# A change to a kernel

A Trainium2 kernel in raw Bass. Each change is traced through the code before it is run; then its result is given, and at the end why.

## The inputs

From the reference program:

~~~python
kernel_name = 'mk_adj_resnorm_d1_adj_r2_b8f45a'
_drawn_inputs = setup_inputs
def setup_inputs(seed: int=0):
    np.random.seed(seed)
    _w = jnp.asarray
    def _rec_inputs():
        import jax
        import jax.numpy as jnp
        _gk = jax.random.key(seed)
        x = -0.0005146 + 1 * jax.random.normal(jax.random.fold_in(_gk, 1), (8, 1024, 128), jnp.float32)
        _w = (1.0 + jnp.arange(1024, dtype=jnp.float32)) ** (-0.5)
        _w = _w / _w.mean()
        _pij = jnp.clip(0.00390625 * _w[:, None] * _w[None, :], 0.0, 1.0)
        _a = jax.random.uniform(jax.random.fold_in(_gk, 2), (8, 1024, 1024)) < _pij
        adj = _a.astype(jnp.int32)
        return (x, adj)
    x, adj = _rec_inputs()
    def _L0_gnn_setup():
        import jax, jax.numpy as jnp
        import numpy as np
        B, N, C, OUT, S = (4, 1024, 128, 128, 25)
        DENSITY = 0.008
        key = jax.random.key(seed)
        kA, kX, kW = jax.random.split(key, 3)
        A = jax.random.bernoulli(kA, DENSITY, (B, N, N)).astype(jnp.int32)
        X = jax.random.normal(kX, (B, N, C), dtype=jnp.float32)
        W = jax.random.normal(kW, (2 * C, OUT), dtype=jnp.float32) * np.float32(1.0 / np.sqrt(2 * C))
        b = jnp.zeros((OUT,), dtype=jnp.float32)
        return {'A': A, 'X': X, 'W': W, 'b': b}
    _L0_gnn_all = _L0_gnn_setup()
    _L0_gnn_in = {k: v for k, v in _L0_gnn_all.items() if k in ('W', 'b')}
    del _L0_gnn_all
    return {'x': x, 'adj': adj, 'L0_gnn_W': _L0_gnn_in['W'], 'L0_gnn_b': _L0_gnn_in['b']}
def setup_inputs(seed=0):
    import zlib
    import numpy as np
    out = dict(_drawn_inputs(seed))
    spreads = {'L0_gnn_b': (0.0, 0.1)}
    factors = {}
    for name, (base, spread) in spreads.items():
        noise = np.random.default_rng([zlib.crc32(name.encode()), seed]).standard_normal(out[name].shape)
        drawn = base * np.exp(spread * noise) if base else spread * noise
        out[name] = jnp.asarray(drawn.astype(out[name].dtype))
    for name, factor in factors.items():
        out[name] = (out[name] * factor).astype(out[name].dtype)
    return out
~~~

## The kernel

This version passes the check below.

~~~python
from contextlib import ExitStack
import numpy as np
import concourse.bass as bass
from concourse import mybir
ALU = mybir.AluOpType
ACT = mybir.ActivationFunctionType
AX = mybir.AxisListType
F32 = mybir.dt.float32
F16 = mybir.dt.float16
BF16 = mybir.dt.bfloat16
I32 = mybir.dt.int32
U32 = mybir.dt.uint32
P = 128
B, N, C = 8, 1024, 128
S = 25
T = N // P
EPS = 1e-5
BIG = 3.0e38
BITS = 8
G = N // BITS
GB = P // BITS
PK = GB + 1
CLS = S + 2
TABLE = N + 1
FULL = 8
HALF = 6
QUARTER = S - FULL - HALF
N_HALF, N_QUARTER = HALF // 2, (QUARTER + 1) // 4
QUADRANTS = [0, 1, 3, 2]
THIRD = slice(2 * P // 4, 3 * P // 4)
SLOTS = [FULL + N_HALF + N_QUARTER, 7, 5, 4, 3, 3, 2, 1]
LAST_SLOT = {1: (3, 3, 96, 128), 2: (2, 4, 64, 128), 3: (3, 3, 0, 96),
             5: (7, 0, 96, 128), 6: (2, 4, 0, 64), 7: (7, 0, 0, 96)}
ROTATE = [(P - a) % P for a in (LAST_SLOT[t][2] if t in LAST_SLOT else 0 for t in range(T))]
GATHERS = [SLOTS[t] - (t in LAST_SLOT and LAST_SLOT[t][0] != t) for t in range(T)]
FIRST = [sum(GATHERS[:t]) for t in range(T + 1)]
LIMIT = [2.0 * N] * CLS
LIMIT[FULL], LIMIT[FULL + 1], LIMIT[FULL + HALF] = 3 * P // 4, P // 2, P // 4
for _t in range(1, T):
    LIMIT[SLOTS[_t]] = min(LIMIT[SLOTS[_t]], _t * P)
    if _t in LAST_SLOT:
        _a, _b = LAST_SLOT[_t][2:]
        LIMIT[SLOTS[_t] - 1] = min(LIMIT[SLOTS[_t] - 1], _t * P + _b - _a)
V0 = 32
V1 = 8
NV = V0 + (T - 1) * V1
ORDER = list(range(2, T)) + [1]
GROUP = {}
_at = 0
for _t in ORDER:
    GROUP[_t] = _at
    _at += SLOTS[_t]
GROUP[0] = GROUP[1] + 8
NG = GROUP[0] + S
EARLY, LATE = [[1, 2], [3]], [4, 5, 6, 7]
LAST = [[0],[1,2,3],[5,6,7],[4]]
GATHER_ORDER = [0,1,2,3,6,5,7,4]
def sort_groups(n):
    return [(0, 1, 1), (4, 8, 2), (1, 4, 3)] if isinstance(n, int) and n == 0 else [(0, 4, 2), (4, 8, 3)]
SPARE = 5
NF = N_HALF + N_QUARTER
FOLD = NV
def column(t, k):
    return V0 + V1 * (t - 1) + k
def scalar_mask(n):
    if isinstance(n, int) and n < 4:
        return [[], [0, 1, 2, 3], [2, 3], [3]][n]
    return [3]
def signs_before(n):
    if isinstance(n, int) and n < 4:
        return sum(len(scalar_mask(m)) for m in range(n))
    return signs_before(3) + len(scalar_mask(3)) + (n - 4) * len(scalar_mask(n))
CONST = {}
_at = 0
for _name, _w in (("pack", PK), ("before", P), ("ident", P), ("base", G), ("classes", CLS),
                  ("limit", CLS), ("bit", BITS), ("power", BITS), ("offset", B), ("node", T), ("minus_node", T)):
    CONST[_name] = (_at, _at + _w)
    _at += _w
NCONST = _at
def constants():
    c = np.zeros((P, NCONST), np.float32)
    p = np.arange(P)
    def put(name, a):
        c[:, CONST[name][0]:CONST[name][1]] = a
    pack = np.zeros((P, PK), np.float32)
    pack[p, p // BITS] = 2.0 ** (p % BITS)
    pack[:, GB] = 1.0
    put("pack", pack)
    put("before", p[:, None] < p[None, :])
    put("ident", p[:, None] == p[None, :])
    put("base", (G - np.arange(G)) * 2.0 ** BITS)
    put("classes", np.arange(CLS))
    put("limit", np.array(LIMIT))
    put("bit", np.arange(BITS))
    put("power", 2.0 ** np.arange(BITS))
    put("offset", np.arange(B) * TABLE)
    node = np.stack([P * t + (p + ROTATE[t]) % P for t in range(T)], axis=1)
    put("node", node)
    put("minus_node", -node)
    return c
def gnn_kernel(nc, x, x_t, table, adj_t, w, bias, const, out):
    with ExitStack() as ctx:
        def sb(name, shape, dt):
            return ctx.enter_context(nc.sbuf_tensor(name, shape, dt))
        def bank(name):
            return ctx.enter_context(nc.psum_tensor(name, [P, 512], F32))
        def sem(name):
            return ctx.enter_context(nc.semaphore(name))
        cst = sb("cst", [P, NCONST], F32)
        count_i = sb("count_i", [P, N], I32)
        pack = sb("pack", [P, PK], BF16)
        before = sb("before", [P, P], BF16)
        ident = sb("ident", [P, P], F16)
        base = sb("base", [P, G], BF16)
        count = sb("count", [P, N], F16)
        power = sb("power", [P, BITS], I32)
        ones = sb("ones", [P, P], BF16)
        ones_row = sb("ones_row", [1, P], F32)
        eps = sb("eps", [P, 1], F32)
        w_self = sb("w_self", [P, C], F32)
        w_agg = sb("w_agg", [P, C], F32)
        bias_row = sb("bias_row", [1, 4 * C], F32)
        raw = sb("raw", [P, T, N], I32)
        mask = sb("mask", [P, T, N], BF16)
        bits = sb("bits", [P, T, T, PK], BF16)
        high = sb("high", [P, T, G], BF16)
        degree = sb("degree", [P, T], F32)
        cls = sb("cls", [P, T], F32)
        same = sb("same", [P, T, CLS], BF16)
        above = sb("above", [P, T, CLS], BF16)
        picked = sb("picked", [P, T, CLS], F32)
        rank = sb("rank", [P, T], F32)
        rank16 = sb("rank16", [P, T], F16)
        rank_row = sb("rank_row", [P, 2, N], F16)
        low = sb("low", [P, B], F32)
        distance = sb("distance", [P, 2, N], F16)
        n_above = sb("n_above", [P, CLS], F32)
        broken = sb("broken", [P, CLS], F32)
        n_broken = sb("n_broken", [P, 1], F32)
        spare_flag = sb("spare_flag", [P, B], I32)
        floor = sb("floor", [P, B, T], F32)
        perm = sb("perm", [P, T, N], BF16)
        perm_t = sb("perm_t", [P, 2, T, N], BF16)
        keys = sb("keys", [P, T, G], F32)
        keys_left = sb("keys_left", [P, G], F32)
        tops = sb("tops", [P, GROUP[0] + V0], F32)
        tops_i = sb("tops_i", [P, NG], I32)
        tops_8 = sb("tops_8", [P, NG], I32)
        numbered = sb("numbered", [P, NG, BITS], F32)
        set_bits = sb("set_bits", [P, NG, BITS], I32)
        found = sb("found", [P, NG, BITS], F32)
        near = sb("near", [P, NV + NF], F32)
        index = sb("index", [P, 2, NV + NF], U32)
        rows = sb("rows", [P, FIRST[T], C], F32)
        head = sb("head", [P, 7, C], F32)
        agg = sb("agg", [P, T, C], F32)
        rest = sb("rest", [P, T, C], F32)
        part = sb("part", [P, 3, T, C], BF16)
        agg_t = sb("agg_t", [P, N], F32)
        x_in = sb("x_in", [P, T, C], F32)
        xt_in = sb("xt_in", [P, N], F32)
        z = sb("z", [P, T, C], F32)
        stats = sb("stats", [P, T, 6], F32)
        mean_var = sb("mean_var", [P, T, 2], F32)
        std = sb("std", [P, T], F32)
        inv_std = sb("inv_std", [P, T], F32)
        shift = sb("shift", [P, T], F32)
        y = sb("y", [P, T, C], F32)
        sp_keys = sb("sp_keys", [P, G], F32)
        sp_index = sb("sp_index", [P, V0], U32)
        sp_rows = sb("sp_rows", [P, SPARE, C], F32)
        sp_agg = sb("sp_agg", [P, 2, T, C], F32)
        banks = [bank(f"bank{i}") for i in range(8)]
        PER = [3, 3, 2]
        def bits_ps(i):
            return banks[i][:, 0:PER[i] * T * PK].rearrange("p (t j k) -> p t j k", t=PER[i], k=PK)
        rank_ps = banks[3][:, 0:T * CLS].rearrange("p (t d) -> p t d", t=T)
        above_ps = banks[3][:, T * CLS:(T + 1) * CLS]
        aggt_ps = (banks[6], banks[3])
        out_ps = (banks[7], banks[2])
        s_const = sem("constants_loaded")
        s_count = sem("count_made")
        s_weights = sem("weights_loaded")
        s_ready = sem("constants_made")
        s_raw = [sem(f"raw_loaded_{q}") for q in range(4)]
        s_mask = [sem(f"mask_made_{q}") for q in range(4)]
        s_sign = sem("signs_made")
        s_packed = sem("bits_packed")
        s_bits = sem("bits_copied")
        s_high = sem("high_made")
        s_class = sem("classes_made")
        s_ranked = sem("rank_sums_made")
        s_rank = sem("rank_made")
        s_above = sem("above_kept")
        s_row_ps = sem("rank_row_made")
        s_row = sem("rank_row_copied")
        s_perm = sem("perm_made")
        s_sorted = sem("keys_sorted")
        s_keys = sem("keys_copied")
        s_extract = sem("keys_used")
        s_index = sem("index_made")
        s_rows = [sem(f"rows_gathered_{t}") for t in range(T)]
        s_reduced = sem("rows_reduced")
        s_free = [sem(f"rows_free_{t}") for t in range(T)]
        s_agg = sem("agg_made")
        s_hi = sem("hi_made")
        s_rest = sem("rest_made")
        s_mid = sem("mid_made")
        s_lo = sem("lo_made")
        s_permt = sem("perm_t_made")
        s_permt_late = sem("perm_t_of_the_last_two_made")
        s_distance = sem("distance_made")
        s_turned = sem("agg_turned")
        s_aggt = sem("agg_t_copied")
        s_x = sem("x_loaded")
        s_xt = sem("x_t_loaded")
        s_self = sem("x_t_multiplied")
        s_lin = sem("linear_made")
        s_z = sem("z_made")
        s_var = sem("variance_made")
        s_std = sem("std_made")
        s_inv = sem("inverse_std_made")
        s_y = sem("y_made")
        s_y_last = sem("last_half_of_y_made")
        s_out = [sem(f"out_stored_{h}") for h in range(2)]
        s_spidx = sem("spare_index_made")
        s_sprows = sem("spare_rows_gathered")
        s_spfree = sem("spare_rows_free")
        s_step = sem("vector_steps")
        s_spare_step = sem("vector_steps_of_the_spare_path")
        def wait(eng, s, value):
            if not isinstance(value, int) or value > 0:
                eng.wait_ge(s, value)
        block = ctx.enter_context(nc.Block())
        @block.sync
        def _(sp):
            def load_adj(n):
                for q in range(4):
                    wait(sp, s_mask[q], n)
                    sp.dma_start(raw[:, 2 * q:2 * q + 2, :],
                                 adj_t[bass.ds(n, 1), 2 * q * P:(2 * q + 2) * P, :]
                                 .rearrange("a (j p) i -> p (a j) i", p=P)).then_inc(s_raw[q], 16)
            def load_x(n):
                wait(sp, s_self, 2 * n)
                sp.dma_start(xt_in[:, :], x_t[bass.ds(n, 1), :, :].rearrange("a c i -> c (a i)")).then_inc(s_xt, 16)
                wait(sp, s_z, 2 * n)
                sp.dma_start(x_in[:, :, :], x[bass.ds(n, 1), :, :].rearrange("a (t p) c -> p (a t) c", p=P)).then_inc(s_x, 16)
            load_adj(0)
            load_adj(1)
            sp.dma_start(w_self[:, :], w[0:C, :]).then_inc(s_weights, 16)
            sp.dma_start(w_agg[:, :], w[C:2 * C, :]).then_inc(s_weights, 16)
            sp.dma_start(bias_row[:, :], bias).then_inc(s_weights, 16)
            load_adj(2)
            load_x(0)
            load_adj(3)
            with sp.Fori(1, B - 3) as n:
                load_adj(n + 3)
                load_x(n)
            for n in range(B - 3, B):
                load_x(n)
            sp.wait_ge(s_y_last, 1)
            sp.dma_start(out[B - 1:B, 512:1024, :].rearrange("a (t p) c -> p (a t) c", p=P), y[:, 4:8, :]).then_inc(s_out[1], 16)
            sp.wait_ge(s_out[1], 16 * B)
        @block.gpsimd
        def _(pool):
            def gather(dst, idx, done):
                pool.indirect_dma_start(dst, None, table, bass.IndirectOffsetOnAxis(ap=idx, axis=0)).then_inc(done, 16)
            def spare(n):
                flag = pool.value_load(spare_flag[0:1, bass.ds(n, 1)], min_val=0, max_val=CLS)
                with pool.If(flag > 0):
                    with pool.Fori(0, T):
                        pool.wait_ge(s_spidx, 1)
                        pool.sem_clear(s_spidx)
                        for k in range(S):
                            if k % SPARE == 0 and k > 0:
                                pool.wait_ge(s_spfree, 1)
                                pool.sem_clear(s_spfree)
                            gather(sp_rows[:, k % SPARE, :], sp_index[:, k:k + 1], s_sprows)
            def gathers(n, side):
                first = isinstance(n, int) and n == 0
                pool.wait_ge(s_index, 1 if first else 3 * n + 3)
                spare(n)
                for t in GATHER_ORDER:
                    if not isinstance(n, int) or n > 0:
                        pool.wait_ge(s_free[t], 1)
                        pool.sem_clear(s_free[t])
                    if first and t == 1:
                        pool.wait_ge(s_index, 3)
                    columns = (list(range(FULL)) + list(range(FOLD, FOLD + NF)) if t == 0 else
                               [column(t, k) for k in range(GATHERS[t])])
                    for k, col in enumerate(columns):
                        if first and t == 0 and k == FULL:
                            pool.wait_ge(s_index, 2)
                        gather(rows[:, FIRST[t] + k, :], index[:, side, col:col + 1], s_rows[t])
            for t in range(T):
                for a, b, node in ((0, P - ROTATE[t], P * t + ROTATE[t]), (P - ROTATE[t], P, P * t)):
                    if a < b:
                        ins = pool.iota(count_i[:, P * t + a:P * t + b], [[1, b - a]], base=node, channel_multiplier=0)
            ins.then_inc(s_count, 1)
            gathers(0, 0)
            gathers(1, 1)
            with pool.Fori(1, B // 2) as pair:
                gathers(2 * pair, 0)
                gathers(2 * pair + 1, 1)
        @block.tensor
        def _(pe):
            def pack_bits(n):
                if isinstance(n, int) and n == 0:
                    pe.wait_ge(s_ready, 2)
                wait(pe, s_row, n)
                wait(pe, s_class, n)
                wait(pe, s_bits, 3 * n)
                wait(pe, s_z, 2 * (n - 3))
                for j in range(T):
                    if j % 2 == 0:
                        pe.wait_ge(s_mask[j // 2], n + 1)
                    for t in range(T):
                        last = nc.tensor.matmul(bits_ps(t // 3)[:, t % 3, j, :], mask[:, j, t * P:(t + 1) * P],
                                                pack[:, :], start=True, stop=True)
                last.then_inc(s_packed, 1)
            def rank_nodes(n):
                pe.wait_ge(s_class, n + 1)
                wait(pe, s_above, n)
                wait(pe, s_rank, n)
                wait(pe, s_aggt, 2 * (n - 3))
                nc.tensor.matmul(rank_ps[:, :, :], before[:, :], same[:, :, :], start=True, stop=False)
                for t in range(T - 1):
                    nc.tensor.matmul(rank_ps[:, t + 1:, :], ones[:, :],
                                     same[:, t:t + 1, :].to_broadcast([P, T - 1 - t, CLS]), start=False, stop=False)
                for t in range(T):
                    nc.tensor.matmul(rank_ps[:, :, :], ones[:, :], above[:, t:t + 1, :].to_broadcast([P, T, CLS]),
                                     start=False, stop=(t == T - 1))
                for t in range(T):
                    last = nc.tensor.matmul(above_ps, ones[:, :], above[:, t, :], start=(t == 0), stop=(t == T - 1))
                last.then_inc(s_ranked, 1)
            def spread_rank(n):
                pe.wait_ge(s_rank, n + 1)
                pe.wait_ge(s_bits, 3 * (n + 1))
                for t in range(T):
                    last = nc.tensor.matmul(banks[t // 4][:, (t % 4) * P:(t % 4 + 1) * P],
                                            rank16[:, t:t + 1].to_broadcast([P, P]), ident[:, :], start=True, stop=True)
                last.then_inc(s_row_ps, 1)
            def sort_keys(n):
                wait(pe, s_keys, 3 * n)
                pe.wait_ge(s_high, n + 1)
                pe.wait_ge(s_perm, 2 * n + 1)
                counted = 0
                for g, (a, b, upto) in enumerate(sort_groups(n)):
                    if b > 1:
                        pe.wait_ge(s_perm, 2 * n + 2)
                    if g == 2:
                        pe.wait_ge(s_keys, 3 * n + 1)
                    for r in range(a, b):
                        dst = banks[4 + r // 4][:, (r % 4) * G:(r % 4 + 1) * G]
                        for t in range(T):
                            weights = perm[:, t, r * P:(r + 1) * P]
                            nc.tensor.matmul(dst, weights, bits[:, t, :, 0:GB], start=(t == 0), stop=False)
                            last = nc.tensor.matmul(dst, weights, high[:, t, :], start=False, stop=(t == T - 1))
                    last.then_inc(s_sorted, upto - counted)
                    counted = upto
            def turn_agg(n, side, h, newest, tiles=range(T), group=0, complete=True):
                if tiles[0] == 0:
                    if h == 0:
                        if isinstance(n, int) and n >= B - 2:
                            pe.wait_ge(s_permt_late, n + 1 - (B - 2))
                        else:
                            pe.wait_ge(s_permt, T * (n + 1))
                        wait(pe, s_aggt, 2 * n - 1)
                    else:
                        wait(pe, s_aggt, 2 * n)
                        pe.wait_ge(s_rank, newest + 1)
                        pe.wait_ge(s_above, newest + 1)
                if h == 0:
                    pe.wait_ge(s_hi, n + 1 + group)
                    pe.wait_ge(s_mid, n + 1 + group)
                    pe.wait_ge(s_lo, n + 1 + group)
                for r in tiles:
                    turned = perm_t[:, side, r, h * 512:(h + 1) * 512]
                    for k in range(3):
                        last = nc.tensor.matmul(aggt_ps[h][:, :], part[:, k, r, :], turned,
                                                start=(r == 0 and k == 0), stop=(complete and r == tiles[-1] and k == 2))
                if complete:
                    last.then_inc(s_turned, 1)
            def out_tiles(h):
                return [(t, out_ps[h][:, (t % 4) * C:(t % 4 + 1) * C]) for t in range(4 * h, 4 * h + 4)]
            def linear_self(n, h, newest):
                pe.wait_ge(s_xt, 16 * (n + 1))
                wait(pe, s_z, 2 * n + h - 1)
                if h == 1:
                    pe.wait_ge(s_bits, 3 * (newest + 1))
                nc.tensor.matmul(out_ps[h][:, :], ones_row[:, :], bias_row[:, :], start=True, stop=False)
                for t, dst in out_tiles(h):
                    last = nc.tensor.matmul(dst, xt_in[:, t * P:(t + 1) * P], w_self[:, :], start=False, stop=False)
                last.then_inc(s_self, 1)
            def linear_agg(n, h):
                pe.wait_ge(s_aggt, 2 * n + h + 1)
                for t, dst in out_tiles(h):
                    last = nc.tensor.matmul(dst, agg_t[:, t * P:(t + 1) * P], w_agg[:, :], start=False,
                                            stop=(t % 4 == 3))
                last.then_inc(s_lin, 1)
            def keep_warm(products, bank):
                for _ in range(products):
                    nc.tensor.matmul(bank[:, :], ident[:, :], count[:, 0:512], start=True, stop=True)
            def step(n, side, first=False, late=False):
                newest = B - 1 if late else n + 2
                if not late:
                    pack_bits(n + 2)
                if not first:
                    for h in range(2):
                        linear_self(n - 1, h, newest)
                if not late:
                    rank_nodes(n + 2)
                if not first:
                    for h in range(2):
                        turn_agg(n - 1, 1 - side, h, newest)
                if not late:
                    spread_rank(n + 2)
                if not first:
                    for h in range(2):
                        linear_agg(n - 1, h)
                if first:
                    keep_warm(5, banks[7])
                if not late:
                    sort_keys(n + 2)
            pack_bits(0)
            keep_warm(5, banks[7])
            rank_nodes(0)
            keep_warm(4, banks[7])
            spread_rank(0)
            keep_warm(1, banks[7])
            sort_keys(0)
            pack_bits(1)
            rank_nodes(1)
            spread_rank(1)
            keep_warm(6, banks[7])
            sort_keys(1)
            step(0, 0, first=True)
            pe.wait_ge(s_weights, 48)
            step(1, 1)
            with pe.Fori(1, B // 2 - 1) as pair:
                for side in range(2):
                    step(2 * pair + side, side)
            step(B - 2, 0, late=True)
            step(B - 1, 1, late=True)
            for h in range(2):
                linear_self(B - 1, h, B - 1)
            pe.wait_ge(s_keys, 3 * B)
            keep_warm(3, banks[4])
            for g, tiles in enumerate(LAST):
                for h in range(2):
                    turn_agg(B - 1, 1, h, B - 1, tiles, g, g == len(LAST) - 1)
            for h in range(2):
                linear_agg(B - 1, h)
        @block.scalar
        def _(act):
            def copy_bits(n):
                act.wait_ge(s_packed, n + 1)
                wait(act, s_sorted, 3 * n)
                for i in range(3):
                    nc.scalar.copy(bits[:, 3 * i:3 * i + PER[i], :, :], bits_ps(i)).then_inc(s_bits, 1)
            def copy_ranks(n, side):
                act.wait_ge(s_row_ps, n + 1)
                wait(act, s_permt, T * (n - 1))
                for h in range(2):
                    ins = nc.scalar.copy(rank_row[:, side, h * 512:(h + 1) * 512], banks[h][:, :])
                ins.then_inc(s_row, 1)
            def copy_keys(n, groups=None):
                wait(act, s_extract, n)
                groups = groups or sort_groups(n)
                counted = 0 if groups[0][0] == 0 else 1
                for a, b, upto in groups:
                    act.wait_ge(s_sorted, 3 * n + upto)
                    nc.scalar.copy(keys[:, a:b, :].rearrange("p t g -> p (t g)"),
                                   banks[4 + a // 4][:, a % 4 * G:(a % 4 + b - a) * G]).then_inc(s_keys, upto - counted)
                    counted = upto
            def make_mask(n, quarters=None):
                quarters = quarters or scalar_mask(n)
                signs = signs_before(n)
                for q in quarters:
                    act.wait_ge(s_raw[q], 16 * (n + 1))
                    act.wait_ge(s_packed, n)
                    quarter = mask[:, 2 * q:2 * q + 2, :]
                    nc.scalar.activation(quarter, raw[:, 2 * q:2 * q + 2, :], ACT.Sign).then_inc(s_sign, 1)
                    act.wait_ge(s_sign, signs + scalar_mask(n).index(q) + 1)
                    nc.scalar.activation(quarter, quarter, ACT.Square).then_inc(s_mask[q], 1)
            def high_part(n, a=0, b=T, group=0):
                act.wait_ge(s_agg, n + 1 + group)
                wait(act, s_turned, 2 * n)
                nc.scalar.copy(part[:, 0, a:b, :], agg[:, a:b, :]).then_inc(s_hi, 1)
            def middle_part(n, a=0, b=T, group=0):
                act.wait_ge(s_rest, n + 1 + group)
                nc.scalar.copy(part[:, 1, a:b, :], rest[:, a:b, :]).then_inc(s_mid, 1)
            def transpose_perm(n, side, tiles):
                act.wait_ge(s_row, n + 1)
                wait(act, s_turned, 2 * (n - 1))
                for t in tiles:
                    wait(act, s_permt, T * n + t - 1)
                    nc.scalar.activation(distance[:, t % 2, :], rank_row[:, side, :],
                                         ACT.Abs, bias=cst[:, CONST["minus_node"][0] + t:CONST["minus_node"][0] + t + 1]
                                         ).then_inc(s_distance, 1)
                    act.wait_ge(s_distance, T * n + t + 1)
                    nc.scalar.activation(perm_t[:, side, t, :], distance[:, t % 2, :],
                                         ACT.Relu, bias=1.0, scale=-1.0).then_inc(s_permt, 1)
            def copy_turned(n, h):
                act.wait_ge(s_turned, 2 * n + h + 1)
                wait(act, s_lin, 2 * (n - 1) + h + 1)
                nc.scalar.copy(agg_t[:, h * 512:(h + 1) * 512], aggt_ps[h][:, :]).then_inc(s_aggt, 1)
            def root(n, h):
                act.wait_ge(s_var, 2 * n + h + 1)
                nc.scalar.activation(std[:, 4 * h:4 * h + 4], mean_var[:, 4 * h:4 * h + 4, 1], ACT.Sqrt,
                                     bias=eps[:, 0:1]).then_inc(s_std, 1)
            def normalise(n, h):
                act.wait_ge(s_inv, 2 * n + h + 1)
                wait(act, s_out[h], 16 * n)
                for t in range(4 * h, 4 * h + 4):
                    ins = nc.scalar.activation(y[:, t, :], z[:, t, :], ACT.Identity, bias=shift[:, t:t + 1],
                                               scale=inv_std[:, t:t + 1])
                ins.then_inc(s_y, 1)
                act.wait_ge(s_y, 2 * n + h + 1)
                act.dma_start(out[bass.ds(n, 1), h * 512:(h + 1) * 512, :].rearrange("a (t p) c -> p (a t) c", p=P),
                              y[:, 4 * h:4 * h + 4, :]).then_inc(s_out[h], 16)
            def step(n, side, first=False, late=False):
                early = isinstance(n, int) and n < 2
                if not (early or late):
                    make_mask(n + 2)
                if not first:
                    high_part(n - 1)
                if not late:
                    copy_bits(n + 2)
                if not first:
                    middle_part(n - 1)
                if not (isinstance(n, int) and n < 2):
                    for h in range(2):
                        normalise(n - 2, h)
                if not late:
                    transpose_perm(n, side, range(0, 3))
                if not first:
                    copy_turned(n - 1, 0)
                if not late:
                    transpose_perm(n, side, range(3, 5))
                if not first:
                    copy_turned(n - 1, 1)
                if not late:
                    transpose_perm(n, side, range(5, T))
                if not late:
                    copy_ranks(n + 2, side)
                if not first:
                    for h in range(2):
                        root(n - 1, h)
                if first:
                    make_mask(3)
                if not late:
                    copy_keys(n + 2)
            act.dma_start(cst[:, :], const).then_inc(s_const, 16)
            act.wait_ge(s_const, 16)
            nc.scalar.copy(ident[:, :], cst[:, CONST["ident"][0]:CONST["ident"][1]]).then_inc(s_ready, 1)
            copy_bits(0)
            make_mask(1, [0, 1])
            copy_keys(0, sort_groups(0)[:1])
            copy_ranks(0, 0)
            make_mask(1, [2, 3])
            copy_keys(0, sort_groups(0)[1:])
            copy_bits(1)
            copy_ranks(1, 1)
            make_mask(2)
            copy_keys(1)
            step(0, 0, first=True)
            step(1, 1)
            with act.Fori(1, B // 2 - 1) as pair:
                for side in range(2):
                    step(2 * pair + side, side)
            step(B - 2, 0, late=True)
            step(B - 1, 1, late=True)
            for g, tiles in enumerate(LAST):
                high_part(B - 1, tiles[0], tiles[-1] + 1, g)
                middle_part(B - 1, tiles[0], tiles[-1] + 1, g)
                if g in (0, len(LAST) - 1):
                    normalise(B - 2, 0 if g == 0 else 1)
            for h in range(2):
                copy_turned(B - 1, h)
            for h in range(2):
                root(B - 1, h)
            normalise(B - 1, 0)
            act.wait_ge(s_out[0], 16 * B)
        @block.vector
        def _(v):
            def const_of(name):
                return cst[:, CONST[name][0]:CONST[name][1]]
            class Steps:
                def __init__(self, semaphore=s_step):
                    self.done, self.semaphore = 0, semaphore
                def __call__(self, ins):
                    ins.then_inc(self.semaphore, 1)
                    self.done += 1
                    return self.done
                def settle(self, upto=None):
                    v.wait_ge(self.semaphore, self.done if upto is None else upto)
                def end(self):
                    self.settle()
                    v.sem_clear(self.semaphore)
            v.wait_ge(s_const, 16)
            setup = Steps()
            for dst, name in ((pack, "pack"), (before, "before"), (base, "base"), (power, "power")):
                setup(v.tensor_copy(dst[:, :], const_of(name)))
            setup(v.memset(ones[:, :], 1.0))
            setup(v.memset(ones_row[:, :], 1.0))
            setup(v.memset(eps[:, :], EPS))
            v.wait_ge(s_count, 1)
            setup(v.tensor_copy(count[:, :], count_i[:, :]))
            setup.end()
            v.sem_inc(s_ready, 1)
            def reduce_slots(dst, src):
                return v.tensor_reduce(dst, src.rearrange("p k c -> p c k"), AX.X, ALU.max)
            def top_eights(step, src, left, dst, rounds, others=()):
                others = list(others)
                for r in range(rounds):
                    for half in range(1 if r == rounds - 1 else 2):
                        if half == 0:
                            made = step(v.max(out=dst[:, 8 * r:8 * r + 8], in_=src))
                        else:
                            made = step(v.match_replace(out=left, in_to_replace=dst[:, 8 * r:8 * r + 8], in_values=src,
                                                        imm_value=0.0))
                            src = left
                        if others:
                            step.settle(made - 1)
                            step(others.pop(0)())
                        step.settle(made)
                assert not others
            def expand(step, a, b):
                m = b - a
                step.settle()
                step(v.tensor_copy(tops_i[:, a:b], tops[:, a:b]))
                step.settle()
                step(v.tensor_scalar(tops_8[:, a:b], tops_i[:, a:b], BITS - 3, (2 * G - 1) * BITS,
                                     ALU.logical_shift_right, ALU.bitwise_and))
                step(v.tensor_tensor(set_bits[:, a:b, :], tops_i[:, a:b].unsqueeze(2).to_broadcast([P, m, BITS]),
                                     power[:, :].unsqueeze(1).to_broadcast([P, m, BITS]), ALU.bitwise_and))
                step.settle(step.done - 1)
                step(v.tensor_tensor(numbered[:, a:b, :], tops_8[:, a:b].unsqueeze(2).to_broadcast([P, m, BITS]),
                                     const_of("bit").unsqueeze(1).to_broadcast([P, m, BITS]), ALU.subtract))
                step.settle()
                step(v.scalar_tensor_tensor(out=found[:, a:b, :], in0=set_bits[:, a:b, :], scalar=0.0,
                                            in1=numbered[:, a:b, :], op0=ALU.not_equal, op1=ALU.mult))
                step.settle()
            flat = found[:, :, :].rearrange("p v k -> p (v k)")
            flat_0 = flat[:, GROUP[0] * BITS:NG * BITS]
            spare_tiles = v.alloc_register("tiles_through_the_spare_path")
            v.reg_mov(spare_tiles, 0)
            flags = [v.alloc_register(f"spare_flag_{side}") for side in range(2)]
            def load_flag(n, side):
                v.reg_mov(flags[side], v.value_load(spare_flag[0:1, bass.ds(n, 1)], min_val=0, max_val=CLS))
            def broken_limit(side):
                return v.snap(flags[side], min_val=0, max_val=CLS) > 0
            def spare(n, side):
                with v.If(broken_limit(side)):
                    with v.Fori(0, T) as t:
                        before = v.snap(spare_tiles, min_val=0, max_val=B * T - 1)
                        v.reg_add(spare_tiles, spare_tiles, 1)
                        step = Steps(s_spare_step)
                        step(v.tensor_copy(sp_keys[:, :], keys[:, bass.ds(t, 1), :].rearrange("p a g -> p (a g)")))
                        step.settle()
                        top_eights(step, sp_keys[:, :], keys_left[:, :], tops[:, GROUP[0]:], V0 // 8)
                        expand(step, GROUP[0], NG)
                        top_eights(step, flat_0, flat_0, near, V0 // 8)
                        step(v.tensor_scalar(sp_index[:, :], near[:, 0:V0],
                                             const_of("offset")[:, bass.ds(n, 1)], None, ALU.add))
                        step.end()
                        v.sem_inc(s_spidx, 1)
                        step = Steps(s_spare_step)
                        for i in range(S // SPARE):
                            v.wait_ge(s_sprows, before * (16 * S) + 16 * SPARE * (i + 1))
                            step(reduce_slots(head[:, i, :], sp_rows[:, :, :]))
                            step.settle()
                            if i < S // SPARE - 1:
                                v.sem_inc(s_spfree, 1)
                        step(v.tensor_reduce(sp_agg[:, side, bass.ds(t, 1), :].rearrange("p a c -> p (a c)"),
                                             head[:, 0:S // SPARE, :].rearrange("p k c -> p c k"), AX.X, ALU.max))
                        step.end()
            def make_mask(n):
                wait(v, s_packed, n)
                for q in range(4):
                    if q in scalar_mask(n):
                        continue
                    v.wait_ge(s_raw[q], 16 * (n + 1))
                    v.tensor_scalar(mask[:, 2 * q:2 * q + 2, :], raw[:, 2 * q:2 * q + 2, :], 0.0, None,
                                    ALU.not_equal).then_inc(s_mask[q], 1)
            def classify(step, n):
                v.wait_ge(s_bits, 3 * (n + 1))
                step(v.tensor_reduce(degree[:, :], bits[:, :, :, GB], AX.X, ALU.add))
                step.settle()
                step(v.tensor_scalar(cls[:, :], degree[:, :], float(CLS - 1), None, ALU.min))
                step.settle()
                a = cls[:, :].unsqueeze(2).to_broadcast([P, T, CLS])
                b = const_of("classes").unsqueeze(1).to_broadcast([P, T, CLS])
                step(v.tensor_tensor(same[:, :, :], a, b, ALU.is_equal))
                v.tensor_tensor(above[:, :, :], a, b, ALU.is_gt).then_inc(s_class, 1)
                wait(v, s_sorted, 3 * n)
                v.scalar_tensor_tensor(out=high[:, :, :].rearrange("p t (j k) -> p t j k", k=GB),
                                       in0=bits[:, :, :, 0:GB], scalar=0.0,
                                       in1=base[:, :].rearrange("p (j k) -> p j k", k=GB).unsqueeze(1).to_broadcast([P, T, T, GB]),
                                       op0=ALU.is_gt, op1=ALU.mult).then_inc(s_high, 1)
            def make_perm(step, n):
                v.wait_ge(s_ranked, n + 1)
                step(v.tensor_tensor(picked[:, :, :], rank_ps[:, :, :], same[:, :, :], ALU.mult))
                v.tensor_copy(n_above[:, :], above_ps).then_inc(s_above, 1)
                step.settle()
                step(v.tensor_reduce(rank[:, :], picked[:, :, :], AX.X, ALU.add))
                step.settle()
                v.tensor_copy(rank16[:, :], rank[:, :]).then_inc(s_rank, 1)
                pieces = ((0, P), (P, N)) if isinstance(n, int) and n == 0 else ((0, N),)
                for a, b in pieces:
                    for t in range(T):
                        ins = v.tensor_scalar(perm[:, t, a:b], count[:, a:b], rank[:, t:t + 1], None, ALU.is_equal)
                    ins.then_inc(s_perm, 2 // len(pieces))
            def check_limits(step, n):
                v.wait_ge(s_above, n + 1)
                a = step(v.tensor_tensor(broken[:, :], n_above[:, :], const_of("limit"), ALU.is_gt))
                step(v.tensor_scalar(floor[:, bass.ds(n, 1), :].rearrange("p a t -> p (a t)"), const_of("node"),
                                     n_above[:, S:S + 1], -BIG, ALU.is_lt, ALU.mult))
                step.settle(a)
                step(v.tensor_reduce(n_broken[:, :], broken[:, :], AX.X, ALU.add))
                step.settle()
                step(v.tensor_copy(spare_flag[:, bass.ds(n, 1)], n_broken[:, :]))
                step(v.tensor_scalar(low[:, bass.ds(n, 1)], n_broken[:, :], 0.0, -BIG, ALU.is_gt, ALU.mult))
            groups_of = [lambda t=t: v.max(out=tops[:, GROUP[t]:GROUP[t] + 8], in_=keys[:, t, :]) for t in ORDER]
            nodes_of = [lambda t=t: v.max(out=near[:, V0 + V1 * (t - 1):V0 + V1 * t],
                                          in_=flat[:, BITS * GROUP[t]:BITS * (GROUP[t] + SLOTS[t])])
                        for t in range(1, T)]
            def head_groups(step, others):
                top_eights(step, keys[:, 0, :], keys_left[:, :], tops[:, GROUP[0]:], V0 // 8, others)
            def head_nodes(step, others):
                top_eights(step, flat_0, flat_0, near, V0 // 8, others)
            def fold(step):
                a, h = FULL, P // 2
                step(v.tensor_copy(near[0:h, FOLD:FOLD + N_HALF], near[0:h, a:a + HALF:2]))
                step(v.tensor_copy(near[h:P, FOLD:FOLD + N_HALF], near[0:h, a + 1:a + HALF:2]))
                a, h = FULL + HALF, P // 4
                c0, c1 = FOLD + N_HALF, FOLD + NF
                for i, s in enumerate(QUADRANTS):
                    k = (QUARTER - i + 3) // 4
                    step(v.tensor_copy(near[s * h:(s + 1) * h, c0:c0 + k], near[0:h, a + i:a + QUARTER:4]))
                step(v.tensor_copy(near[THIRD, c1 - 1:c1], near[THIRD, FULL:FULL + 1]))
            def share(step):
                step.settle(step.done - 1)
                for t, (host, slot, a, b) in LAST_SLOT.items():
                    if host != t:
                        to, own = column(host, slot), column(t, SLOTS[t] - 1)
                        step(v.tensor_copy(near[a:b, to:to + 1], near[a:b, own:own + 1]))
            def to_index(n, side, a, b):
                return v.tensor_scalar(index[:, side, a:b], near[:, a:b], const_of("offset")[:, bass.ds(n, 1)], None, ALU.add)
            def best_groups(step, n):
                v.wait_ge(s_keys, 3 * (n + 1))
                check_limits(step, n)
                head_groups(step, groups_of)
            def make_index(step, n, side):
                head_nodes(step, nodes_of)
                fold(step)
                share(step)
                step.settle()
                to_index(n, side, 0, NV + NF).then_inc(s_index, 3)
                spare(n, side)
                v.sem_inc(s_extract, 1)
            def first_head_index(step):
                check_limits(step, 0)
                v.wait_ge(s_keys, 1)
                g = GROUP[0]
                step(v.max(out=tops[:, g:g + 8], in_=keys[:, 0, :]))
                expand(step, g, g + 8)
                step(v.max(out=near[:, 0:8], in_=flat_0[:, 0:8 * BITS]))
                step.settle()
                to_index(0, 0, 0, 8).then_inc(s_index, 1)
                head_groups(step, ())
                expand(step, g, NG)
                head_nodes(step, ())
                fold(step)
                step.settle()
                to_index(0, 0, FOLD, FOLD + NF).then_inc(s_index, 1)
                load_flag(0, 0)
            def other_groups(step):
                for work in groups_of:
                    step(work())
                    step.settle()
            def first_other_index(step):
                v.wait_ge(s_keys, 3)
                other_groups(step)
                expand(step, 0, GROUP[0])
                for work in nodes_of:
                    step(work())
                step.settle()
                share(step)
                step.settle()
                to_index(0, 0, V0, NV).then_inc(s_index, 1)
                spare(0, 0)
                v.sem_inc(s_extract, 1)
            def transpose_perm(n, side):
                v.wait_ge(s_row, n + 1)
                v.wait_ge(s_turned, 2 * (n - 1))
                for t in range(T):
                    ins = v.tensor_scalar(perm_t[:, side, t, :], rank_row[:, side, :],
                                          const_of("node")[:, t:t + 1], None, ALU.is_equal)
                ins.then_inc(s_permt_late, 1)
            def reduce_head(step, n):
                wait(v, s_lo, n)
                v.wait_ge(s_rows[0], 16 * SLOTS[0] * (n + 1))
                r0, r1, r2 = FULL, FULL + N_HALF, SLOTS[0]
                assert r2 - r1 == 3
                last = rows[:, r2 - 1, :]
                made = step(v.tensor_tensor(head[:, 3, :], rows[:, r1, :], rows[:, r1 + 1, :], ALU.max))
                step(reduce_slots(head[:, 0, :], rows[:, 0:r0, :]))
                step.settle(made)
                for some in (slice(0, 64), slice(96, 128)):
                    step(v.tensor_tensor(head[some, 3, :], head[some, 3, :], last[some, :], ALU.max))
                made = step(reduce_slots(head[:, 1, :], rows[:, r0:r1, :]))
                step.settle(made - 1)
                step(v.tensor_tensor(agg[THIRD, 0, :], head[THIRD, 0, :], last[THIRD, :], ALU.max))
                for i in range(1, 4):
                    step(v.tensor_copy(head[0:32, 3 + i, :], head[32 * i:32 * i + 32, 3, :]))
                step.settle(made)
                step(v.tensor_copy(head[0:64, 2, :], head[64:128, 1, :]))
                step(v.tensor_copy(agg[96:128, 0, :], head[96:128, 0, :]))
                step.settle(step.done - 1)
                v.sem_inc(s_free[0], 1)
                step(reduce_slots(agg[32:64, 0, :], head[32:64, 0:3, :]))
                step(reduce_slots(agg[0:32, 0, :], head[0:32, :, :]))
            def reduce_tiles(step, n, tiles):
                made = {}
                for t in tiles:
                    v.wait_ge(s_rows[t], 16 * GATHERS[t] * (n + 1))
                    whole = SLOTS[t] - (t in LAST_SLOT)
                    src = rows[:, FIRST[t]:FIRST[t] + whole, :]
                    if whole > 1:
                        made[t] = step(reduce_slots(agg[:, t, :], src))
                    elif whole == 1:
                        made[t] = step(v.tensor_copy(agg[:, t, :], src[:, 0, :]))
                    else:
                        a, b = LAST_SLOT[t][2:]
                        step(v.tensor_copy(agg[a:b, t, :], rows[a:b, FIRST[t], :]))
                        step(v.memset(agg[b:P, t, :], 0.0))
                for t, (host, slot, a, b) in LAST_SLOT.items():
                    if max(t, host) in tiles and SLOTS[t] > 1:
                        step.settle(made.get(t))
                        step(v.tensor_tensor(agg[a:b, t, :], agg[a:b, t, :], rows[a:b, FIRST[host] + slot, :], ALU.max))
            def free_rows(step, tiles):
                step.settle()
                for t in tiles:
                    v.sem_inc(s_free[t], 1)
            def finish_agg(step, n, side, a=0, b=T):
                with v.If(broken_limit(side)):
                    step.settle()
                    spare_step = Steps(s_spare_step)
                    for t in range(a, b):
                        spare_step(v.tensor_scalar(agg[:, t, :], sp_agg[:, side, t, :], floor[:, bass.ds(n, 1), t], None,
                                                   ALU.max))
                    spare_step.end()
                    v.sem_inc(s_agg, 1)
                with v.Else():
                    step.settle()
                    v.sem_inc(s_agg, 1)
            def split_rest(n, a=0, b=T, group=0):
                v.wait_ge(s_hi, n + 1 + group)
                pieces = [(floor[:, bass.ds(n, 1), 0], 0, 1)] if a == 0 else []
                if b > 1:
                    pieces.append((low[:, bass.ds(n, 1)], max(a, 1), b))
                for scalar, i, j in pieces:
                    ins = v.scalar_tensor_tensor(out=rest[:, i:j, :], in0=agg[:, i:j, :], scalar=scalar,
                                                 in1=part[:, 0, i:j, :], op0=ALU.max, op1=ALU.subtract)
                ins.then_inc(s_rest, 1)
            def split_low(n, a=0, b=T, group=0):
                v.wait_ge(s_mid, n + 1 + group)
                v.tensor_tensor(part[:, 2, a:b, :], rest[:, a:b, :], part[:, 1, a:b, :], ALU.subtract).then_inc(s_lo, 1)
            def layer_norm(step, n, h):
                tiles = range(4 * h, 4 * h + 4)
                v.wait_ge(s_x, 16 * (n + 1))
                v.wait_ge(s_lin, 2 * n + h + 1)
                wait(v, s_y, 2 * (n - 1) + h + 1)
                v.scalar_tensor_tensor(out=z[:, 4 * h:4 * h + 4, :], in0=out_ps[h][:, :].rearrange("p (t c) -> p t c", c=C),
                                       scalar=0.0, in1=x_in[:, 4 * h:4 * h + 4, :],
                                       op0=ALU.max, op1=ALU.add).then_inc(s_z, 1)
                v.wait_ge(s_z, 2 * n + h + 1)
                for t in tiles:
                    step(v.bn_stats(stats[:, t, :], z[:, t, :]))
                step.settle()
                for t in tiles:
                    ins = v.bn_aggr(mean_var[:, t, :], stats[:, t, :])
                ins.then_inc(s_var, 1)
            def invert(step, n, halves):
                for h in halves:
                    v.wait_ge(s_std, 2 * n + h + 1)
                    step(v.reciprocal(inv_std[:, 4 * h:4 * h + 4], std[:, 4 * h:4 * h + 4]))
                step.settle()
                for h in halves:
                    v.scalar_tensor_tensor(out=shift[:, 4 * h:4 * h + 4], in0=mean_var[:, 4 * h:4 * h + 4, 0], scalar=-1.0,
                                           in1=inv_std[:, 4 * h:4 * h + 4], op0=ALU.mult, op1=ALU.mult).then_inc(s_inv, 1)
            def step_of(step, n, side, first=False, late=False, last=False):
                if not late:
                    make_mask(n + 2)
                if not first:
                    reduce_tiles(step, n - 1, LATE)
                    finish_agg(step, n - 1, 1 - side)
                    free_rows(step, [2] + LATE)
                if first:
                    reduce_head(step, n)
                if not last:
                    if not first:
                        best_groups(step, n + 1)
                    else:
                        v.wait_ge(s_keys, 3 * (n + 1) + 2)
                        check_limits(step, n + 1)
                        head_groups(step, ())
                        v.wait_ge(s_keys, 3 * (n + 2))
                        other_groups(step)
                        load_flag(n + 1, 1 - side)
                        expand(step, 0, NG)
                        make_index(step, n + 1, 1 - side)
                if not first:
                    split_rest(n - 1)
                if not late:
                    classify(step, n + 2)
                if not first:
                    split_low(n - 1)
                    if not last:
                        expand(step, 0, NG)
                if not late:
                    make_perm(step, n + 2)
                if not first:
                    if not last:
                        load_flag(n + 1, 1 - side)
                        make_index(step, n + 1, 1 - side)
                    reduce_head(step, n)
                if late:
                    transpose_perm(n, side)
                if not first:
                    layer_norm(step, n - 1, 0)
                reduce_tiles(step, n, EARLY[0])
                if not first:
                    layer_norm(step, n - 1, 1)
                free_rows(step, [1])
                if not last:
                    reduce_tiles(step, n, EARLY[1])
                    free_rows(step, EARLY[1])
                if not first:
                    invert(step, n - 1, range(2))
            step = Steps()
            make_mask(0)
            classify(step, 0)
            make_perm(step, 0)
            first_head_index(step)
            classify(step, 1)
            first_other_index(step)
            make_perm(step, 1)
            step_of(step, 0, 0, first=True)
            step_of(step, 1, 1)
            step.end()
            with v.Fori(1, B // 2 - 1) as pair:
                step = Steps()
                for side in range(2):
                    step_of(step, 2 * pair + side, side)
                step.end()
            step = Steps()
            step_of(step, B - 2, 0, late=True)
            step_of(step, B - 1, 1, late=True, last=True)
            for g, tiles in enumerate(LAST):
                a, b = tiles[0], tiles[-1] + 1
                reduce_tiles(step, B - 1, [t for t in tiles if t > 2])
                finish_agg(step, B - 1, 1, a, b)
                split_rest(B - 1, a, b, g)
                split_low(B - 1, a, b, g)
            for h in range(2):
                layer_norm(step, B - 1, h)
            for h in range(2):
                invert(step, B - 1, [h])
            v.wait_ge(s_inv, 2 * B)
            v.wait_ge(s_out[1], 16 * (B - 1))
            for t in range(T // 2, T):
                ins = v.tensor_scalar(y[:, t, :], z[:, t, :], inv_std[:, t:t + 1], shift[:, t:t + 1], ALU.mult, ALU.add)
            ins.then_inc(s_y_last, 1)
            step.end()
_INS = ["x", "x_t", "table", "adj_t", "w", "bias", "const"]
def kernel(x, adj, L0_gnn_W, L0_gnn_b):
    import concourse.bacc as _bacc
    from concourse.bass_utils import run_bass_kernel_spmd as _run
    x = np.ascontiguousarray(x)
    arrays = {
        "x": x,
        "x_t": np.ascontiguousarray(x.transpose(0, 2, 1)),
        "table": np.concatenate([np.zeros((B, 1, C), x.dtype), x[:, ::-1]], axis=1).reshape(B * TABLE, C),
        "adj_t": np.ascontiguousarray(np.asarray(adj).transpose(0, 2, 1)),
        "w": np.ascontiguousarray(L0_gnn_W),
        "bias": np.tile(np.asarray(L0_gnn_b).reshape(1, C), (1, 4)),
        "const": constants(),
    }
    nc = _bacc.Bacc("TRN2", target_bir_lowering=False, num_devices=1)
    args = [nc.dram_tensor(f"in_{k}", arrays[k].shape, mybir.dt.from_np(arrays[k].dtype), kind="ExternalInput").ap()
            for k in _INS]
    out = nc.dram_tensor("out_0", (B, N, C), F32, kind="ExternalOutput").ap()
    gnn_kernel(nc, *args, out)
    r = _run(nc, [{f"in_{k}": arrays[k] for k in _INS}], core_ids=[0])
    return r.results[0]["out_0"]
~~~

## The check

Each version is built for the chip and then run in the instruction-level simulator with its race detector on. The run must end, and the outputs must be finite and agree with the reference within bounds. A version can fail by a data race, a semaphore race, a deadlock, NaN or inf, wrong values, a read of memory that it has not written, or a refusal by the build. The simulator fills memory that was never written with NaN and refuses most reads of bytes that still belong to an earlier tile.

## Change 1, to the kernel above

~~~diff
--- before.py
+++ after.py
@@ -53,8 +53,8 @@
 GROUP[0] = GROUP[1] + 8
 NG = GROUP[0] + S
 EARLY, LATE = [[1, 2], [3]], [4, 5, 6, 7]
-LAST = [[0],[1,2,3],[5,6,7],[4]]
-GATHER_ORDER = [0,1,2,3,6,5,7,4]
+LAST = [[0],[4],[5,6,7],[1,2,3]]
+GATHER_ORDER = [0,4,5,7,6,2,1,3]
 def sort_groups(n):
     return [(0, 1, 1), (4, 8, 2), (1, 4, 3)] if isinstance(n, int) and n == 0 else [(0, 4, 2), (4, 8, 3)]
 SPARE = 5
~~~

### Trace

1. The diff has one hunk with two lines. `LAST` keeps [0] first but moves [4] to group 1 and [1,2,3] to group 3; [5,6,7] stays at group 2. It sets the order of the final batch in PE, ScalarE and VectorE, touching `agg`, `rest`, `part`, banks 6 and 3, and `s_agg`, `s_hi`, `s_rest`, `s_mid`, `s_lo`. `GATHER_ORDER` goes from 0,1,2,3,6,5,7,4 to 0,4,5,7,6,2,1,3. It sets the order in which gpsimd waits on `s_free[t]`, reads `index` and fills `rows`.

2. `LAST` on PE: does accumulation still open and close once? `start=(r == 0 and k == 0)` fires in group 0, which still holds tile 0. `complete` is `g == len(LAST) - 1`, and the stop falls on r=3, k=2 of [1,2,3]. Each bank gets 24 matmuls, one start and one stop. The `tiles[0] == 0` waits stay in group 0.

3. `LAST` on VectorE: are all rows reduced before their group? The last `step_of` reduces `EARLY[0]` = [1,2] and skips [3]. The groups then reduce [], [4], [5,6,7], [3]. Shared slots go by `max(t, host) in tiles`: tile 1 with host 3 is handled in group 3, just before `finish_agg(..., 1, 4)`. Tile 5 with host 7, and tile 6 with host 2, fall in group 2; host 2's rows were waited for in `EARLY[0]`. Tile 4 has no entry.

4. Group counters: `high_part` waits `s_agg >= 8+g`, `split_rest` waits `s_hi >= 8+g`, and PE waits `s_lo >= 8+g`. All engines enumerate the same list, so values 8 to 11 match. Slices 4:5, 5:8 and 1:4 are contiguous, and `split_rest` with a=4, b=5 takes only the `low` piece. `LAST` therefore holds.

5. `GATHER_ORDER`, steady state: can `s_free` deadlock? For batch n, `free[0]` comes in vector step n-1 from `reduce_head(n-1)`. `free[4]`, and then 5, 7, 6 and 2, come from `free_rows(step, [2] + LATE)` at the head of step n, which needs only batch n-1 gathers already issued. `free[1]` and `free[3]` came in step n-1. Vector then needs tiles 0, 1, 2, 3 of batch n, all issuable by then. A middle trip, n=4, runs through; gathers of tiles 1 and 3 merely come later. No cycle exists.

6. `GATHER_ORDER`, first batch: which waits protect the index columns? `gathers(0, 0)` begins with `pool.wait_ge(s_index, 1 if first else 3 * n + 3)`, so 1. Tile 0 uses columns 0..7, and at k=8 it executes `pool.wait_ge(s_index, 2)` before the six fold columns. The third wait sits under `if first and t == 1: pool.wait_ge(s_index, 3)`.

7. In the old order t=1 followed t=0 directly, so that wait covered tiles 1 to 7. Now tiles 4, 5, 7, 6 and 2 are gathered before t=1. When they issue, only `s_index >= 2` is known.

8. Who writes their columns? `column(t, k)` is 32+8(t-1)+k: tile 4 reads 56, 57, 58; tile 5 starts at 64, tile 7 at 80, tile 6 at 72, tile 2 at 40. `first_head_index` writes only 0..7 (first increment) and FOLD..FOLD+5, that is 88..93 (second). Columns 32..87 of side 0 are written by `to_index(0, 0, V0, NV).then_inc(s_index, 1)` in `first_other_index`, the third increment.

9. Does another wait order them? The n=0 path skips `s_free`. `spare(0)` on gpsimd ran earlier, and its flag load waits for nothing later. Between increments two and three vector runs `classify(step, 1)`, `wait_ge(s_keys, 3)`, seven `max` operations, an `expand` and seven more. Gpsimd in that span has six fold gathers, then goes to column 56 unblocked. The Trainium skill states that engines are independent and synchronise only through semaphores, so the index read and the vector write of the same bytes are unordered.

10. Does the later t=1 wait repair this? It only precedes tiles 1 and 3, after five tiles' descriptors were issued. Later batches wait for 3n+3 at the top and are safe.

11. What appears first? The read/write conflict on `index[:, 0, 40:87]` has no ordering edge on any schedule. If gpsimd arrives before the vector write, which the work in step 9 makes plausible, the index is also unwritten fill and may lead out of bounds; that depends on timing. The conflict itself does not, so a data race ranks first, with an unwritten or out-of-bounds read as the close alternative. The forecast is failure in the first batch.

Verdict before the run: it fails with a data race (chance of passing: 3 in 100).

### Result

The version failed with a data race.

~~~text
RaceCondition: Single-core race (core 0)
WRITE(index) without proper synchronization with prior op READ(index) that updates rows_gathered_4 to 16, but this WRITE only waited on rows_gathered_4 >= 0.
Prior Instruction I-307 :  PL DMACopy out=[dt.float32@rows_set+3712:[[4608, 128], [1, 128]]] in=[dt.float32@in_table_set:[[128, 8200], [1, 128]], dt.uint32@index_set+56:[[188, 128], [1, 1]], R[Pool_last_index_305]] queue=qPoolDynamic mode=Copy oob_is_err=True cce_op=AluOpType.bypass single_packet=False ant_dge_precooked=False  update:S[rows_gathered_4]+=16
Current Instruction I-3885 : DVE TensorScalarPtr wait:S[vector_steps]>=68 out=[dt.uint32@index_set+32:[[188, 128], [1, 56]]] in=[dt.float32@near_set+32:[[94, 128], [1, 56]], dt.float32@cst_set+471:[[495, 128], [1, 1]]] op0=AluOpType.add reverse0=False op1=AluOpType.bypass reverse1=False apply_transpose=False is_tensor_scalar_addr=False is_scalar_tensor_tensor=False is_tensor_tensor_scan=False negate_second_output=False  update:S[index_made]++1
~~~

## Trying a fix

Steps 6 to 8 found it. I-307 updates `rows_gathered_4` and reads `index_set+56`, the column `column(4, 0)`. I-3885 is the `to_index(0, 0, V0, NV)` write, 56 columns from 32. `GATHER_ORDER` put tile 4 before the wait keyed to `t == 1`. That wait must precede the first tile after 0.

~~~diff
--- before.py
+++ after.py
@@ -285,5 +285,5 @@
                         pool.wait_ge(s_free[t], 1)
                         pool.sem_clear(s_free[t])
-                    if first and t == 1:
+                    if first and t == GATHER_ORDER[1]:
                         pool.wait_ge(s_index, 3)
                     columns = (list(range(FULL)) + list(range(FOLD, FOLD + NF)) if t == 0 else
~~~

The wait for `s_index` at 3 now precedes tile 4, so every gather from columns 32 to 87 of batch 0 follows the write. Tile 0 keeps its waits for 1 and 2. The vector path to the third increment needs no gathered rows unless the spare path runs, so the earlier wait closes no cycle. The remaining risk is a fault in the new order of `LAST` or the `s_free` waits that the first race hid; the counts and slices recounted there agree. Chance of passing: 93 in 100.

The patched version passed the check.

The run confirms that the wait moved to `GATHER_ORDER[1]` removes the race, with `LAST` and `GATHER_ORDER` kept; the patched version was not run on a chip. This cures the fault and gives up only the unsafe early start. The same wait at the end of tile 0's turn would also do. The forecast's "unless the spare path runs" is false: `to_index(0, 0, V0, NV)` increments before `spare(0, 0)` is called.

## Why change 1 failed

Conflicting accesses on different engines need a semaphore between them, by the Trainium skill's architecture page and by the message. Before the change, tile 1 came right after tile 0, so the wait keyed to its number stood ahead of tiles 2 to 7 as well.

A chip could be harmed too: nothing stops a gather from using an index not yet written, giving wrong rows or an out-of-range address (not run).

The trace in hindsight. The verdict was right. Steps 6 to 9 decided it. One range is wrong: step 11 says "`index[:, 0, 40:87]`", but the early gathers read only 12 columns: 56 to 58, 64 and 65, 80, 72, and 40 to 44, so the highest is 80. The failing run settles that the pair is unordered. It leaves open whether unwritten fill would actually be used as an index, the alternative in step 11; the patched version closes that too, since every such gather follows the third increment. The failing run does not test the clearance of `LAST` in steps 2 to 4, nor that of the steady state in step 5. The patched version keeps both new lists and passes, which agrees with those steps.

To carry over. When a loop over tiles is reordered, look for a wait guarded by one tile's number (here `t == 1`) and check that every iteration that relied on it still comes after it.
